# A change to a kernel

A Trainium2 kernel in raw Bass. Each change is traced through the code before it is run; then its result is given, and at the end why.

## The inputs

From the reference program:

~~~python
kernel_name = 'mk_gnn_preln_d1_gnn_r8_5a9f36'
_drawn_inputs = setup_inputs
def setup_inputs(seed: int=0):
    np.random.seed(seed)
    _w = jnp.asarray
    def _rec_inputs():
        import jax
        import jax.numpy as jnp
        _gk = jax.random.key(seed)
        x = -0.000202 + 1 * jax.random.normal(jax.random.fold_in(_gk, 1), (6250, 64), jnp.float32)
        src = jax.random.randint(jax.random.fold_in(_gk, 2), (200000,), 0, 6250, jnp.int32)
        dst = jax.random.randint(jax.random.fold_in(_gk, 3), (200000,), 0, 6250, jnp.int32)
        _o = jnp.argsort(dst, stable=True)
        src = src[_o]
        dst = dst[_o]
        return (x, src, dst)
    x, src, dst = _rec_inputs()
    def _L0_gnn_setup():
        import jax, jax.numpy as jnp
        import numpy as np
        N_NODES = 12500
        N_EDGES = 200000
        D = 64
        def _ngcf_conv(x, W1, W2, src, dst, n_nodes):
            ones = jnp.ones(src.shape[0], dtype=x.dtype)
            deg_out = jnp.clip(jax.ops.segment_sum(ones, src, num_segments=n_nodes), 1.0)
            deg_in = jnp.clip(jax.ops.segment_sum(ones, dst, num_segments=n_nodes), 1.0)
            norm = jax.lax.rsqrt(deg_out[src] * deg_in[dst])
            h_src = x[src]
            h_dst = x[dst]
            msg = (h_src @ W1 + h_src * h_dst @ W2) * norm[:, None]
            agg = jax.ops.segment_sum(msg, dst, num_segments=n_nodes)
            return x @ W1 + agg
        key = jax.random.key(seed)
        ks = jax.random.split(key, 8)
        s = 1.0 / np.sqrt(D)
        return {'x': jax.random.normal(ks[0], (N_NODES, D), dtype=jnp.float32), 'edge_src': jax.random.randint(ks[1], (N_EDGES,), 0, N_NODES, dtype=jnp.int32), 'edge_dst': jax.random.randint(ks[2], (N_EDGES,), 0, N_NODES, dtype=jnp.int32), 'W1_1': jax.random.normal(ks[3], (D, D), dtype=jnp.float32) * s, 'W2_1': jax.random.normal(ks[4], (D, D), dtype=jnp.float32) * s, 'W1_2': jax.random.normal(ks[5], (D, D), dtype=jnp.float32) * s, 'W2_2': jax.random.normal(ks[6], (D, D), dtype=jnp.float32) * s}
    _L0_gnn_all = _L0_gnn_setup()
    _L0_gnn_in = {k: v for k, v in _L0_gnn_all.items() if k in ('W1_1', 'W2_1', 'W1_2', 'W2_2')}
    del _L0_gnn_all
    return {'x': x, 'src': src, 'dst': dst, 'L0_gnn_W1_1': _L0_gnn_in['W1_1'], 'L0_gnn_W2_1': _L0_gnn_in['W2_1'], 'L0_gnn_W1_2': _L0_gnn_in['W1_2'], 'L0_gnn_W2_2': _L0_gnn_in['W2_2']}
def setup_inputs(seed=0):
    import zlib
    import numpy as np
    out = dict(_drawn_inputs(seed))
    spreads = {}
    factors = {}
    for name, (base, spread) in spreads.items():
        noise = np.random.default_rng([zlib.crc32(name.encode()), seed]).standard_normal(out[name].shape)
        drawn = base * np.exp(spread * noise) if base else spread * noise
        out[name] = jnp.asarray(drawn.astype(out[name].dtype))
    for name, factor in factors.items():
        out[name] = (out[name] * factor).astype(out[name].dtype)
    return out
~~~

## The kernel

This version passes the check below. Parts that the changes do not touch are left out, as marked.

~~~python
from contextlib import ExitStack
import concourse.bass as bass
from concourse import mybir
from concourse.alu_op_type import AluOpType as ALU
FP32 = mybir.dt.float32
BF16 = mybir.dt.bfloat16
FP16 = mybir.dt.float16
FP8 = mybir.dt.float8e4
FP8E5 = mybir.dt.float8e5
I32 = mybir.dt.int32
U32 = mybir.dt.uint32
I16 = mybir.dt.int16
U16 = mybir.dt.uint16
ACT = mybir.ActivationFunctionType
AX = mybir.AxisListType
NODES, D, EDGES = 6250, 64, 200000
P, Q = 125, 50
BLOCKS = 49
WORDS = 16
PERWORD = 8
GROUPS = BLOCKS * WORDS
TILES, ROWS = 7, 112
PER_TILE = BLOCKS // TILES
SPAN = 384
STEPS = SPAN // 128
# ... lines 26 to 28 left out
SROWS = EDGES // ROWLEN
SAMPLES = ROWLEN // GRAIN
LASTBEGIN = (EDGES - SPAN) // GRAIN
LOS_RING = 3
HOT_RING = 4
SAVED_RING = 2
EARLY_TILES = 4
EPS = 1e-5
UNIT = 2.0 ** -9
# ... lines 38 to 40 left out
SC0 = 2.0 ** 12
PITCH = 130
PIECE = 7
HALF = 8 * (Q - 1)
COLS = HALF + Q - 1
UNITS = 2 * BLOCKS
USTEPS = BSTEPS // 2
# ... lines 48 to 52 left out
EARLY = 26
LATE = 40
class Kit:
    pass
class Chain:
    def __init__(self, eng, sem):
        self.eng, self.sem, self.n = eng, sem, 0
    def __call__(self, ins):
        self.n += 1
        ins.then_inc(self.sem, 1)
# ... lines 63 to 66 left out
def node_rows(dram, s, b0, b1):
    rows = 32
    if b1 == BLOCKS and b0 == BLOCKS - 1:
        rows = len(range(128 * b0 + s, NODES, 4))
    return bass.AP(dram.tensor, dram.offset + (128 * b0 + s) * D, [[4 * D, rows], [128 * D, b1 - b0], [1, D]]), rows
def gnn(nc, x, src, dst, w1_1, w2_1, w1_2, w2_2, out):
    weights = (w1_1, w2_1, w1_2, w2_2)
    with ExitStack() as ctx:
        flag = ctx.enter_context(nc.sbuf_tensor("flag", [1, 1], I32))
# ... lines 76 to 81 left out
def fast_path(nc, c, x, src, dst, weights, out, flag):
    def sb(name, shape, dt):
        return c.enter_context(nc.sbuf_tensor(name, shape, dt))
    def ps(name, shape, dt=FP32):
        return c.enter_context(nc.psum_tensor(name, shape, dt))
    def sem(name):
        return c.enter_context(nc.semaphore(name))
    stab = nc.dram_tensor("samples", [SROWS, SAMPLES], I32, kind="Internal").ap()
    rtab = nc.dram_tensor("rows_table", [ROWS, 3, SPAN], FP16, kind="Internal").ap()
# ... lines 91 to 93 left out
    words = sb("words", [128, BLOCKS, Q, WORDS], U16)
    x_sb = sb("x_sb", [128, BLOCKS, D], FP32)
    h = sb("h", [128, BLOCKS, D], FP32)
    late = sb("late", [128, BLOCKS * PITCH], FP16)
    los = sb("los", [128, LOS_RING, BSTEPS, 128], BF16)
    hots = sb("hots", [128, HOT_RING, USTEPS, Q - 1], FP16)
# ... lines 100 to 115 stand in the diff
    group0 = sb("group0", [ROWS, TILES], FP32)
    offset = sb("offset", [ROWS, TILES], FP32)
    before = sb("before", [ROWS, TILES], FP32)
    begin = sb("begin", [ROWS, TILES], FP32)
    begin_i = sb("begin_i", [ROWS, TILES], U32)
# ... lines 121 to 127 left out
    stats = sb("stats", [128, BLOCKS, 6], FP32)
# ... lines 129 to 134 left out
    power = sb("power", [128, 1], FP32)
    scale1 = sb("scale1", [128, 1], FP32)
    unscale1 = sb("unscale1", [128, 1], FP32)
# ... lines 138 to 150 stand in the diff
        at = t * 4 * SPAN if t < EARLY_TILES else (BLOCKS - 9 + 2 * (t - EARLY_TILES)) * Q * WORDS
        home = late if t < EARLY_TILES else flat_words
        fine.append(home[0:ROWS, at:at + 4 * SPAN].bitcast(I32).rearrange("p (k e) -> p k e", k=2))
    parts1 = late[:].rearrange("p (q c) -> p q c", c=PITCH)
    los_flat = los[:].rearrange("p a s c -> p (a s c)")
    los_1, los_2 = los_flat[:, BSTEPS * 128:2 * BSTEPS * 128], los_flat[:, 2 * BSTEPS * 128:]
    dst_i = los_2[0:SROWS, 0:2 * ROWLEN].bitcast(I32)
    later = los_2[0:SROWS, 2 * ROWLEN:2 * ROWLEN + GROUPS]
    first = los_2[0:SROWS, 2 * ROWLEN + GROUPS:2 * ROWLEN + 3 * GROUPS].bitcast(FP32)
    window = los_1[0:ROWS, 0:2 * TILES * SAMPLES].bitcast(I32).rearrange("p (t e) -> p t e", t=TILES)
    samples = los_1[0:SROWS, 2 * TILES * SAMPLES:2 * (TILES + 1) * SAMPLES].bitcast(I32)
    junk = los_1[0:ROWS, 2 * (TILES + 1) * SAMPLES:(3 * TILES + 2) * SAMPLES].rearrange("p (t e) -> p t e", t=TILES)
    words_late = flat_words[:, (BLOCKS - 3) * Q * WORDS:].bitcast(FP32)
    wabs = words_late[:, 448:512]
    norms = words_late[:, 512:640]
    of_v = words_late[0:96, 640:640 + 3 * (Q - 1)].rearrange("p (k v) -> p k v", k=3)
    parts0 = los_flat[:, 0:BLOCKS * PITCH].bitcast(FP16).rearrange("p (q c) -> p q c", c=PITCH)
# ... lines 168 to 175 stand in the diff
    work_f = work[:].bitcast(FP32)
    s_hi = [work_f[:, i * D:(i + 1) * D] for i in range(2)]
    s_sum = [work_f[:, (2 + i) * D:(3 + i) * D] for i in range(2)]
    g1 = [work_f[:, (4 + i) * D:(5 + i) * D] for i in range(2)]
    pair = [work_f[:, (6 + 2 * i) * D:(8 + 2 * i) * D].rearrange("p (k f) -> p k f", k=2) for i in range(2)]
    pair_t = [work_f[:, (10 + 2 * i) * D:(12 + 2 * i) * D] for i in range(2)]
    slab = [ps(f"slab{i}", [128, 512]) for i in range(2)]
    diff = [ps(f"diff{i}", [128, 2, 512]) for i in range(2)]
    turn_t = ps("turn_t", [128, 512])
    iota_bank = ps("iota_bank", [128, 512])
    bound_ps = turn_t[:, 3 * 128:3 * 128 + D]
# ... lines 187 to 193 stand in the diff
    dst_in = sem("dst_in")
    consts = sem("consts")
    samples_ready = sem("samples_ready")
# ... lines 197 to 217 left out
    words_copied = sem("words_copied")
    hist_added = sem("hist_added")
    turned = sem("turned")
    keys_ready = sem("keys_ready")
    los_ready = sem("los_ready")
    slab_ready = sem("slab_ready")
    slab_saved = sem("slab_saved")
# ... lines 225 to 232 left out
    pool_steps = sem("pool_steps")
    stats_ready = sem("stats_ready")
    normed = sem("normed")
# ... lines 236 to 241 stand in the diff
    tile_ready = sem("tile_ready")
    acc_ready = sem("acc_ready")
    hi_saved = sem("hi_saved")
    s_ready = sem("s_ready")
    clip_ready = sem("clip_ready")
    root_ready = sem("root_ready")
# ... lines 248 to 251 left out
    z_used = sem("z_used")
    g1_ready = sem("g1_ready")
    hi1_ready = sem("hi1_ready")
# ... lines 255 to 259 left out
    POSITIONS = 2 * BLOCKS
    BEGIN = {t: UPT * (t - 1) - 8 for t in range(2, TILES)}
    DECODE = {u0 + after: (t, step) for t, u0 in BEGIN.items() for step, after in enumerate((0, 1, 2, 8, 9))}
# ... lines 263 to 267 left out
    STATS, PER_BLOCK = 11, 5
    MOMENTS = {38: 0, 39: 1, 40: 2}
# ... lines 270 to 275 stand in the diff
    def pairs_of(u):
        return (STEPS * (u + 1) + 1) // 2
    def pairs_beside(u):
        first = 3 * (u // 2) + 4
        return [m for m in ((first, first + 1) if u % 2 == 0 else (first + 2,)) if m < UNITS * STEPS // 2]
    with nc.Block() as block:
        @block.sync
        def _(sp):
# ... lines 284 to 294 left out
            for layer in range(2):
                for k in range(2):
                    sp.dma_start(wt[k * D:(k + 1) * D, layer], weights[2 * layer + k]).then_inc(w_in, 16)
            sp.wait_ge(stack_zeroed, 1)
            sp.wait_ge(rows_ready, 1)
            for j in range(PER_TILE):
                for k in range(3):
                    sp.dma_start(stack[32 * k:32 * k + 16, 0, j], rows[16 * j:16 * j + 16, k]).then_inc(first_in[j], 16)
            for t in range(1, TILES):
                sp.wait_ge(rows_ready, t + 1)
                sp.dma_start(rtab, rows[:]).then_inc(rows_out, 16)
# ... lines 306 to 321 left out
        def _(pool):
            nc.gpsimd.iota(first, [[PERWORD, GROUPS]], base=0, channel_multiplier=0,
                           allow_small_or_imprecise_dtypes=True).then_inc(consts, 1)
            nc.gpsimd.iota(group0[:], [[PERWORD * ROWS, TILES]], base=0, channel_multiplier=PERWORD,
# ... lines 326 to 331 left out
            nc.gpsimd.iota(word_no[:], [[1, WORDS]], base=0, channel_multiplier=0,
                           allow_small_or_imprecise_dtypes=True).then_inc(consts, 1)
            nc.gpsimd.memset(identb[:], 0.0).then_inc(consts, 1)
            nc.gpsimd.memset(ident[:], 0.0).then_inc(consts, 1)
# ... lines 336 to 342 stand in the diff
            def find_window(t):
                nc.gpsimd.indirect_dma_start(
                    out=window[:, t, :], out_offset=None, in_=stab,
                    in_offset=bass.IndirectOffsetOnAxis(ap=row_i[:, t:t + 1], axis=0)).then_inc(
                        window_in[min(t, 1)], 16)
            def fetch(t, k):
                nc.gpsimd.indirect_dma_start(
                    out=fine[t][:, k], out_offset=None, in_=(src_rows, dst_rows)[k],
# ... lines 351 to 360 stand in the diff
            p = Chain(pool, pool_steps)
            def decode(t, step):
                sources, targets = fine[t][:, 0], fine[t][:, 1]
                if step == 0:
                    pool.wait_ge(fine_in[t], 32)
                    pool.wait_ge(rows_ready, t)
                    p(nc.gpsimd.tensor_scalar(q_i, sources, -63.5, 1.0 / 128, ALU.add, ALU.mult))
                elif step == 1:
                    p(nc.gpsimd.tensor_scalar(q_rows[:], q_i, -float(MID), 1.0, ALU.add, ALU.mult))
                elif step == 2:
                    nc.gpsimd.tensor_scalar(place, targets, offset[:, t:t + 1], 2048.0, ALU.add,
                                            ALU.mult).then_inc(place_ready, 1)
                elif step == 3:
                    pool.wait_ge(exact_ready, t - 1)
                    p(nc.gpsimd.tensor_tensor(out=rows[:, 1], in0=q_rows[:], in1=rows[:, 0], op=ALU.mult))
                else:
                    nc.gpsimd.tensor_tensor(out=rows[:, 2], in0=q_rows[:], in1=rows[:, 1],
                                            op=ALU.mult).then_inc(rows_ready, 1)
            def moments(n):
                mean_e, mean_o = stats[:, :, 1], stats[:, :, 4]
                if n == 0:
                    pool.wait_ge(stats_ready, BLOCKS)
                    p(nc.gpsimd.tensor_tensor(out=neg_mean[:], in0=mean_e, in1=mean_o, op=ALU.add))
                    p(nc.gpsimd.tensor_tensor(out=spread[:, 0], in0=mean_e, in1=mean_o, op=ALU.subtract))
# ... lines 385 to 387 left out
                else:
                    p(nc.gpsimd.tensor_tensor(out=spread[:, 1], in0=stats[:, :, 2], in1=stats[:, :, 5], op=ALU.add))
                    p(nc.gpsimd.tensor_scalar(spread[:, 0], spread[:, 0], D / 4.0, 0.0, ALU.mult, ALU.add))
                    nc.gpsimd.tensor_tensor(out=var[:], in0=spread[:, 0], in1=spread[:, 1],
                                            op=ALU.add).then_inc(var_ready, 1)
            def apply_norm(step, i):
                qs = slice(i * PIECE, (i + 1) * PIECE)
# ... lines 395 to 433 left out
        def _(dve):
# ... lines 435 to 468 left out
            def decode_early(t):
# ... lines 470 to 476 left out
                nc.vector.scalar_tensor_tensor(p_rows[:], q_i, -128.0, sources, ALU.mult, ALU.add).then_inc(p_saved, 1)
# ... lines 478 to 482 left out
            def weigh(t):
                dve.wait_ge(place_ready, t - 1)
                dve.wait_ge(turned, t)
                nc.vector.scalar_tensor_tensor(p_rows[:], q_i, -128.0, fine[t][:, 0], ALU.mult, ALU.add).then_inc(p_saved, 1)
                dve.wait_ge(rows_out, 16 * (t - 1))
                nc.vector.scalar_tensor_tensor(rows[:, 0].bitcast(U16), place, 8 * 2048.0, place, ALU.is_le,
                                               ALU.mult).then_inc(exact_ready, 1)
            def low_hots(b):
                steps = slice(b * BSTEPS, (b + 1) * BSTEPS)
                dve.wait_ge(keys_ready, b // PER_TILE + 1)
                if b >= LOS_RING:
                    dve.wait_ge(slab_ready, 2 * (b - LOS_RING + 1))
                key = keys[:, steps, :].unsqueeze(2).to_broadcast([128, BSTEPS, 64, 2])
                val = (iota_ps.rearrange("e (v t) -> e v t", t=2).unsqueeze(1)
                       .to_broadcast([128, BSTEPS, 64, 2]))
                nc.vector.tensor_tensor(out=los[:, b % LOS_RING].rearrange("e s (v t) -> e s v t", t=2),
                                        in0=key, in1=val, op=ALU.is_equal).then_inc(los_ready, 1)
            def norm_stats(b):
                if b == STATS:
                    dve.wait_ge(x_in, 16 * 8)
                for q in range(PER_BLOCK * (b - STATS), min(PER_BLOCK * (b - STATS + 1), BLOCKS)):
                    if q >= 0:
                        nc.vector.bn_stats(stats[:, q], x_sb[:, q]).then_inc(stats_ready, 1)
# ... lines 506 to 508 left out
            def second_scale():
                dve.wait_ge(bound_ready, 1)
                nc.vector.tensor_reduce(out=bound[:], in_=bound_ps, axis=AX.X, op=ALU.max).then_inc(bound_read, 1)
                dve.wait_ge(bound_read, 1)
                v(nc.vector.tensor_scalar(bound[:], bound[:], 2.0 ** -60, None, ALU.max))
                v(nc.vector.tensor_scalar(power[:].bitcast(I32), bound[:].bitcast(I32), 0x7F800000, None,
                                          ALU.bitwise_and))
                v(nc.vector.tensor_scalar(scale1[:].bitcast(I32), power[:].bitcast(I32), -1.0, float(254 << 23),
                                          ALU.mult, ALU.add))
# ... lines 518 to 529 stand in the diff
                        ins = nc.vector.tensor_scalar(to, packed, 2 * s, 0x03030303, ALU.logical_shift_right,
                                                      ALU.bitwise_and)
                ins.then_inc(tile_ready, 1)
            find_begin(0, 1)
            decode_early(0)
            for b in range(BLOCKS):
# ... lines 536 to 540 left out
                if b in WEIGH_BESIDE:
                    weigh(WEIGH_BESIDE[b])
                if b == FIRST_SCALE:
                    first_scale()
                if b == SECOND_SCALE:
                    second_scale()
                norm_stats(b)
# ... lines 548 to 585 stand in the diff
                dve.wait_ge(hi_saved, n + 1)
                if n < BLOCKS:
                    dve.wait_ge(root_ready, n + 1)
# ... lines 589 to 595 stand in the diff
                                            ALU.max).then_inc(clip_ready, 1)
                dve.wait_ge(s_ready, n + 1)
                nc.vector.tensor_tensor(out=pair[a][:, 1], in0=s_sum[a], in1=h[:, b], op=ALU.mult)
                if n < BLOCKS:
                    dve.wait_ge(clip_ready, n + 1)
                nc.vector.scalar_tensor_tensor(pair[a][:, 0], h[:, b], root[:, b:b + 1], s_sum[a],
                                               ALU.mult, ALU.add).then_inc(pair_ready, 1)
                if n < BLOCKS:
                    v(nc.vector.reciprocal(rdi[:, b:b + 1], root[:, b:b + 1]))
                    v(nc.vector.tensor_tensor(out=rdi_sc1[:, b:b + 1], in0=rdi[:, b:b + 1], in1=rdo_sc1[:, b:b + 1],
                                              op=ALU.mult))
            def finish(n):
                b, a = n % BLOCKS, n % 2
                dve.wait_ge(z_ready, n + 1)
                if n < BLOCKS:
                    if n >= 2:
                        dve.wait_ge(hi1_ready, n - 1)
                    nc.vector.tensor_scalar(g1[a], turn_z[a][:, 0:D], rdi_sc1[:, b:b + 1], 0.0,
                                            ALU.mult, ALU.max).then_inc(g1_ready, 1)
                    dve.wait_ge(hi1_ready, n + 1)
                    nc.vector.tensor_tensor(out=parts1[:, b, D:2 * D], in0=g1[a], in1=parts1[:, b, 0:D],
                                            op=ALU.subtract).then_inc(parts1_ready, 1)
# ... lines 618 to 626 stand in the diff
                                            op=ALU.add).then_inc(totals_ready, 1)
                if n == BLOCKS + 4:
                    dve.wait_ge(totals_summed, 1)
                    v(nc.vector.tensor_scalar(checks[:], sum_ps[0:1, 0:2], float(EDGES), None, ALU.is_equal))
                    v(nc.vector.tensor_tensor(out=flag[:], in0=checks[:, 0:1], in1=checks[:, 1:2], op=ALU.mult))
                if n < POSITIONS:
# ... lines 633 to 640 stand in the diff
            for t in range(TILES):
                ins = nc.tensor.matmul(row_ps[0:ROWS, t:t + 1], later[:, t * ROWS:(t + 1) * ROWS], onesb[0:SROWS],
                                       start=True, stop=True)
            ins.then_inc(rows_counted, 1)
            def turn(t):
# ... lines 646 to 650 left out
                for j in range(STEPS):
                    ins = nc.tensor.matmul(turn_t[:, j * ROWS:(j + 1) * ROWS], p_rows[:, j * 128:(j + 1) * 128],
                                           identb[0:ROWS, 0:ROWS], start=True, stop=True)
                ins.then_inc(turned, 1)
            def weigh_hots(m):
                if m >= 2:
                    pe.wait_ge(weights_ready, m - 1)
                for bank, (u, k) in enumerate(slots(m)):
# ... lines 659 to 664 left out
                    ins = nc.tensor.matmul(diff[m % 2][:, bank, 0:HALF],
                                           stack[0:80, t % 2, j, k * 128:(k + 1) * 128],
                                           select[0:80, i * HALF:(i + 1) * HALF], start=True, stop=True)
                ins.then_inc(diff_ready, 1)
            def products(u):
                if u >= 2:
                    pe.wait_ge(slab_saved, u - 1)
                pe.wait_ge(weights_ready, pairs_of(u))
                pe.wait_ge(los_ready, u // 2 + 1)
                mine = slab[u % 2][:]
                for step in range(USTEPS):
                    group = step // STEPS
                    to = bass.AP(mine.tensor, mine.offset, [mine.ap[0], [(group + 1) * BLOCKS, 2], [1, BLOCKS]])
                    pairs = hots[:, u % HOT_RING, step].bitcast(FP8E5).rearrange("e (v k) -> e k v", k=2)
                    ins = nc.tensor.matmul(to, los[:, u // 2 % LOS_RING, u % 2 * USTEPS + step], pairs,
                                           start=(step == 0), stop=(step == USTEPS - 1), skip_group_check=True)
                ins.then_inc(slab_ready, 1)
# ... lines 682 to 686 left out
            for u in range(UNITS):
# ... lines 688 to 694 left out
                if u == BOUND:
                    pe.wait_ge(wabs_ready, 1)
                    pe.wait_ge(consts, 14)
# ... lines 698 to 704 stand in the diff
                if n >= 2:
                    pe.wait_ge(t_saved, n - 1)
                nc.tensor.transpose(t_ps[a][:, 0:128], pair[a].rearrange("p k f -> p (k f)"),
                                    ident[:]).then_inc(t_ready, 1)
            def weigh(n):
                a = n % 2
                pe.wait_ge(t_saved, n + 1)
                if n >= 2:
                    if n - 2 < BLOCKS:
                        pe.wait_ge(z_used, n - 1)
                    else:
                        pe.wait_ge(y_ready, n - 1 - BLOCKS)
# ... lines 717 to 741 stand in the diff
                                         stop=True).then_inc(totals_summed, 1)
                ins.then_inc(acc_ready, 1)
            turn_pair(POSITIONS - 1)
            weigh(POSITIONS - 1)
        @block.scalar
        def _(act):
            def save_keys(t):
                act.wait_ge(turned, t + 1)
                to = keys[:, t * ROWS * STEPS:(t + 1) * ROWS * STEPS, :].rearrange("e (i j) d -> e j i d", j=STEPS)
                nc.scalar.activation(to, turn_t[:, 0:STEPS * ROWS].rearrange("e (j i) -> e j i", j=STEPS)
                                     .unsqueeze(3).to_broadcast([128, STEPS, ROWS, 2]), ACT.Copy).then_inc(keys_ready, 1)
            def save_weights(m):
                act.wait_ge(diff_ready, m + 1)
                (u, k), (u1, k1) = slots(m)
                if u1 >= HOT_RING:
                    act.wait_ge(slab_ready, u1 - HOT_RING + 1)
                to = hots[:, u % HOT_RING, k]
                step = ((u1 - u) * USTEPS + k1 - k) * BLOCKS
                nc.scalar.activation(bass.AP(to.tensor, to.offset, [to.ap[0], [step, 2], [STEPS * BLOCKS, 8], [1, BLOCKS]]),
                                     diff[m % 2][:, :, 0:HALF].rearrange("p i (g v) -> p i g v", v=BLOCKS),
                                     ACT.Relu, scale=BOTH / EDGE_UNIT).then_inc(weights_ready, 1)
            def save_words(u):
                act.wait_ge(slab_ready, u + 1)
                if u // 2 >= SAVED_RING:
                    act.wait_ge(words_copied, u // 2 - SAVED_RING + 1)
                    act.wait_ge(hist_added, u // 2 - SAVED_RING + 2)
                nc.scalar.activation(saved[:, u // 2 % SAVED_RING, u % 2], slab[u % 2][:, 0:COLS], ACT.Copy,
                                     bias=MAGIC).then_inc(slab_saved, 1)
# ... lines 770 to 772 left out
            for u in range(UNITS):
# ... lines 774 to 776 left out
                    save_keys(KEYS_AFTER[u])
                if u == STD_AFTER:
                    act.wait_ge(var_ready, 1)
# ... lines 780 to 792 stand in the diff
            def save_t(n):
                act.wait_ge(t_ready, n + 1)
# ... lines 795 to 824 stand in the diff
        return c.enter_context(nc.sbuf_tensor(name, shape, dt))
    def ps(name, shape, c=c, dt=FP32):
        return c.enter_context(nc.psum_tensor(name, shape, dt))
    def sem(name, c=c):
        return c.enter_context(nc.semaphore(name))
    kit.sb, kit.ps, kit.sem = sb, ps, sem
# ... lines 831 to 838 left out
    kit.rdo = sb("e_rdo", [128, Q], FP32)
    kit.rdi = sb("e_rdi", [128, Q], FP32)
    h, wt, ident = kit.h, kit.wt, kit.ident
    with ExitStack() as c1:
# ... lines 843 to 852 left out
        with nc.Block() as block:
# ... lines 854 to 866 left out
            def _(dve):
# ... lines 868 to 872 left out
                nc.vector.tensor_tensor(out=h[0:P], in0=h[0:P], in1=mean[:].unsqueeze(2).to_broadcast([P, Q, D]),
                                        op=ALU.add).then_inc(centred, 1)
                dve.wait_ge(squared, 1)
                v(nc.vector.tensor_reduce(out=var[:], in_=sq[:], axis=AX.X, op=ALU.add))
                nc.vector.tensor_scalar(var[:], var[:], 1.0 / D, EPS, ALU.mult, ALU.add).then_inc(var_ready, 1)
# ... lines 878 to 885 left out
            def _(act):
# ... lines 887 to 889 left out
                nc.scalar.activation(var[:], var[:], ACT.Sqrt).then_inc(std_ready, 1)
    return kit
def general_path(nc, kit):
    x_v, out_v, src, dst = kit.x_v, kit.out_v, kit.src, kit.dst
    sb, ps, sem, tally = kit.sb, kit.ps, kit.sem, kit.tally
    ident, ones, wt, h, rdo, rdi = kit.ident, kit.ones, kit.wt, kit.h, kit.rdo, kit.rdi
    TILES = EDGES // P
    gtab = nc.dram_tensor("g_table", [NODES, D], FP32, kind="Internal").ap()
    stab = nc.dram_tensor("s_table", [NODES + P, D], FP32, kind="Internal").ap()
    with ExitStack() as c:
# ... lines 900 to 914 left out
        rows = sb("e_rows", [P, D], FP32, c)
        sums = sb("e_sums", [P, D], FP32, c)
# ... lines 917 to 936 left out
        def scatter(name, to, gather):
            with ExitStack() as c1:
# ... lines 939 to 950 left out
                with nc.Block() as block:
                    @block.sync
                    def _(sp):
# ... lines 954 to 958 left out
                        with sp.Fori(0, TILES) as t:
# ... lines 960 to 962 left out
                            sp.dma_start(to_row[:], to.rearrange("(t p) -> t p", p=P)[bass.ds(t, 1), :]
                                         .to_broadcast([P, P])).then_inc(indices, 16)
# ... lines 965 to 972 left out
                    def _(pool):
                        pool.wait_ge(tables, 32 if gather else 16)
                        pool.sem_inc(tile_free, 1)
                        with pool.Fori(0, TILES) as t:
                            if gather:
                                wait_alone(pool, indices, t * PER_TILE + PER_TILE, tally)
                                nc.gpsimd.indirect_dma_start(
                                    out=rows[:], out_offset=None, in_=gtab,
                                    in_offset=bass.IndirectOffsetOnAxis(ap=from_i[:], axis=0)).then_inc(gathered, 16)
                            wait_alone(pool, put_ready, t + 1, tally)
                            wait_alone(pool, sums_ready, t + 1, tally)
                            nc.gpsimd.indirect_dma_start(
                                out=stab, out_offset=bass.IndirectOffsetOnAxis(ap=put[:], axis=0), in_=sums[:],
                                in_offset=None, compute_op=ALU.add).then_inc(scattered, 16)
# ... lines 987 to 989 left out
                    def _(dve):
                        with dve.Fori(0, TILES) as t:
# ... lines 992 to 1002 left out
                            nc.vector.tensor_tensor(out=gap[:], in0=spare[:], in1=to_f[:],
                                                    op=ALU.subtract).then_inc(index_steps, 1)
                            wait_alone(dve, index_steps, t * 4 + 4, tally)
                            nc.vector.scalar_tensor_tensor(put[:], gap[:], repeats[:], to_f[:], ALU.mult,
                                                           ALU.add).then_inc(put_ready, 1)
                            wait_alone(dve, added, t + 1, tally)
                            nc.vector.tensor_copy(sums[:], sums_ps[:, 0:D]).then_inc(sums_ready, 1)
# ... lines 1010 to 1029 left out
        for n, (to, r) in enumerate(((src, rdo), (dst, rdi))):
            scatter(f"e_deg{n}", to, False)
            with nc.Block() as block:
                @block.vector
                def _(dve):
                    nc.vector.tensor_scalar(r[0:P], s[:, :, 0], 1.0, None, ALU.max).then_inc(clipped, 1)
                    dve.wait_ge(rooted, n + 1)
                    nc.vector.reciprocal(r[0:P], r[0:P]).then_inc(inverted, 1)
                    dve.wait_ge(inverted, n + 1)
                @block.scalar
                def _(act):
                    act.wait_ge(clipped, n + 1)
                    nc.scalar.activation(r[0:P], r[0:P], ACT.Sqrt).then_inc(rooted, 1)
        for layer in range(2):
            with nc.Block() as block:
                @block.vector
                def _(dve):
                    nc.vector.tensor_tensor(out=g[:], in0=h[0:P], in1=rdo[0:P].unsqueeze(2).to_broadcast([P, Q, D]),
                                            op=ALU.mult).then_inc(made, 1)
                    dve.wait_ge(made, layer + 1)
            scatter(f"e_s{layer}", dst, True)
            with ExitStack() as c1:
                x_in = sem(f"e_x_in{layer}", c1) if layer == 1 else None
                y_ready = sem(f"e_y_ready{layer}", c1) if layer == 1 else None
                y_out = sem(f"e_y_out{layer}", c1) if layer == 1 else None
                with nc.Block() as block:
                    @block.vector
                    def _(dve):
                        with dve.Fori(0, Q) as q:
# ... lines 1059 to 1063 left out
                            wait_alone(dve, z_ready, q + layer * Q + 1, tally)
# ... lines 1065 to 1067 left out
                            wait_alone(dve, zt_ready, q + layer * Q + 1, tally)
                            nc.vector.tensor_tensor(out=zo[:], in0=z_ps[:, 0:D], in1=zt[:],
                                                    op=ALU.add).then_inc(zo_ready, 1)
                            wait_alone(dve, zo_ready, q + layer * Q + 1, tally)
                            nc.vector.tensor_scalar(h[0:P, col], zo[:].unsqueeze(1), 0.0 if layer == 0 else -3.4e38,
                                                    None, ALU.max).then_inc(h_ready, 1)
                            wait_alone(dve, h_ready, q + layer * Q + 1, tally)
                        if layer == 1:
                            dve.wait_ge(x_in, 16)
                            nc.vector.tensor_tensor(out=h[0:P], in0=h[0:P], in1=g[:], op=ALU.add).then_inc(y_ready, 1)
                    @block.tensor
                    def _(pe):
                        with pe.Fori(0, Q) as q:
                            wait_alone(pe, tri_ready, q + layer * Q + 1, tally)
# ... lines 1082 to 1084 left out
                            wait_alone(pe, tri_t_ready, q + layer * Q + 1, tally)
# ... lines 1086 to 1091 left out
                    def _(act):
                        with act.Fori(0, Q) as q:
                            wait_alone(act, turned, q + layer * Q + 1, tally)
                            nc.scalar.activation(tri_t[:], tri_ps[:, 0:3 * P].rearrange("f (k p) -> f k p", k=3),
                                                 ACT.Copy).then_inc(tri_t_ready, 1)
# ... lines 1097 to 1122 left out
~~~

## The check

Each version is built for the chip and then run in the instruction-level simulator with its race detector on. The run must end, and the outputs must be finite and agree with the reference within bounds. A version can fail by a data race, a semaphore race, a deadlock, NaN or inf, wrong values, a read of memory that it has not written, or a refusal by the build. The simulator fills memory that was never written with NaN and refuses most reads of bytes that still belong to an earlier tile.

## Change 1, to the kernel above

~~~diff
--- before.py
+++ after.py
@@ -100,16 +100,12 @@
     saved = sb("saved", [128, SAVED_RING, 2, COLS], FP32)
     mixed = sb("mixed", [128, KEYLEN + STACKLEN], BF16)
     work = sb("work", [128, 4 * SPAN], I32)
-    p_rows = sb("p_rows_sb", [ROWS, SPAN], BF16)
-    q_rows = sb("q_rows", [ROWS, SPAN], FP16)
-    rows = sb("rows", [ROWS, 3, SPAN], FP16)
-    select = sb("select", [96, WORDS * (Q - 1)], FP16)
+    early = sb("early", [128, 2 * Q * 32], FP16)
     part_i = sb("part_i", [96, 1], I32)
     part_f = sb("part_f", [96, 1], FP32)
     word_no = sb("word_no", [96, WORDS], FP32)
     mask = sb("mask", [96, WORDS], FP32)
     hist = sb("hist", [128, 2, Q - 1], I32)
-    degrees = sb("degrees", [128, Q - 1], I32)
     last = sb("last", [SROWS, 1], FP32)
     row_f = sb("row_f", [ROWS, TILES], FP32)
     row_i = sb("row_i", [ROWS, TILES], U32)
@@ -138,13 +134,14 @@
     rdo = sb("rdo", [128, BLOCKS], FP32)
     rdo_sc0 = sb("rdo_sc0", [128, BLOCKS], FP32)
     rdo_sc1 = sb("rdo_sc1", [128, BLOCKS], FP32)
-    deg_in = sb("deg_in", [128, BLOCKS], FP32)
-    root_in = sb("root_in", [128, BLOCKS], FP32)
-    root = sb("root", [128, BLOCKS], FP32)
-    rdi = sb("rdi", [128, BLOCKS], FP32)
-    rdi_sc1 = sb("rdi_sc1", [128, BLOCKS], FP32)
     totals = sb("totals", [128, 2], FP32)
     checks = sb("checks", [1, 2], FP32)
+    rows = early[0:ROWS, 0:3 * SPAN].rearrange("p (k e) -> p k e", k=3)
+    p_rows = early[0:ROWS, 3 * SPAN:4 * SPAN].bitcast(BF16)
+    q_rows = early[0:ROWS, 4 * SPAN:5 * SPAN]
+    select = early[0:96, 5 * SPAN:5 * SPAN + WORDS * (Q - 1)]
+    of_stats = stats[:].rearrange("p b s -> p (b s)")
+    deg_in, root_in, root, rdi, rdi_sc1, degrees = [of_stats[:, i * BLOCKS:(i + 1) * BLOCKS] for i in range(6)]
     flat_words = words[:].rearrange("p b q w -> p (b q w)")
     fine = []
     for t in range(TILES):
@@ -168,8 +165,9 @@
     scaled = los_flat[:, 128 * 64:128 * 64 + 2 * BLOCKS * D].bitcast(FP32).rearrange("p (q f) -> p q f", f=D)
     keys = mixed[:, 0:KEYLEN].rearrange("p (s t) -> p s t", t=2)
     stack = mixed[:, KEYLEN:KEYLEN + STACKLEN].bitcast(FP16).rearrange("p (a j e) -> p a j e", a=2, j=PER_TILE)
-    tiles = mixed[:, 0:Q * 128].bitcast(FP8).rearrange("p (a q c) -> p a q c", a=2, c=128)
-    tile_words = mixed[:, 0:Q * 128].bitcast(I32).rearrange("p (a q c) -> p a q c", a=2, c=32)
+    tile_homes = [mixed[:, i * Q * 64:(i + 1) * Q * 64] for i in range(2)] + [early[:]]
+    tiles = [home.bitcast(FP8).rearrange("p (q c) -> p q c", c=128) for home in tile_homes]
+    tile_words = [home.bitcast(I32).rearrange("p (q c) -> p q c", c=32) for home in tile_homes]
     q_i = work[0:ROWS, 0:SPAN]
     p_i = work[0:ROWS, SPAN:2 * SPAN]
     place = work[0:ROWS, 2 * SPAN:3 * SPAN].bitcast(FP32)
@@ -187,7 +185,7 @@
     row_ps = diff[1][:, 1, 0:TILES]
     iota_pairs = iota_bank[:, 0:64]
     iota_ps = iota_pairs.bitcast(BF16)
-    acc = [diff[0][:, i] for i in range(2)]
+    acc = [diff[0][:, 0], diff[0][:, 1], iota_bank]
     turn_z = [diff[1][:, i] for i in range(2)]
     t_ps = [turn_t, slab[0]]
     sum_ps = slab[1]
@@ -236,6 +234,8 @@
     h_ready = sem("h_ready")
     deg_ready = sem("deg_ready")
     deg_rooted = sem("deg_rooted")
+    deg_summed = sem("deg_summed")
+    rdo_ready = sem("rdo_ready")
     scaled_ready = sem("scaled_ready")
     hi0_ready = sem("hi0_ready")
     parts0_ready = sem("parts0_ready")
@@ -270,6 +270,10 @@
     STD_AFTER, STD_BESIDE = 42, 25
     APPLY = 51
     NORM = {APPLY + 3 * i: (i % 2, i // 2) for i in range(2 * (BLOCKS // PIECE))}
+    PIECES = ((0, 3), (3, 7), (7, 14), (14, 21), (21, 28), (28, 35), (35, 42), (42, 49))
+    TOGETHER = 3
+    TURNS = {3: {20: 0}, 4: {9: 1, 26: 2}, 5: {9: 3, 26: 4}}
+    WEIGHS = {3: {40: 0}, 4: {18: 1, 40: 2}, 5: {18: 3, 40: 4}}
     STORES = ((0, 16), (16, 32), (32, 42), (42, 48), (48, 49))
     def slots(m):
         return [((2 * m + i) // STEPS, (2 * m + i) % STEPS) for i in range(2)]
@@ -336,7 +340,7 @@
             pool.wait_ge(consts, 8)
             nc.gpsimd.affine_select(out=identb[:], in_=identb[:], compare_op=ALU.not_equal, fill=1.0,
                                     base=0, pattern=[[-1, 128]], channel_multiplier=1).then_inc(consts, 1)
-            nc.gpsimd.memset(hist[:].bitcast(FP32), -(2.0 ** -53)).then_inc(hist_added, 1)
+            nc.gpsimd.memset(hist[:].bitcast(FP32), -(2.0 ** 97)).then_inc(hist_added, 1)
             nc.gpsimd.memset(words[:, :, Q - 1:Q, :], 0).then_inc(consts, 1)
             pool.wait_ge(row_ready, 1)
             pool.wait_ge(samples_out, 32)
@@ -351,10 +355,11 @@
                     in_offset=bass.IndirectOffsetOnAxis(ap=begin_i[:, t:t + 1], axis=0)).then_inc(fine_in[t], 16)
             def keep_words(b):
                 pool.wait_ge(slab_saved, 2 * b + 2)
-                pool.wait_ge(hist_added, b + 1)
                 both = saved[:, b % SAVED_RING]
-                nc.gpsimd.tensor_tensor(out=hist[:], in0=hist[:], in1=both[:, :, 0:Q - 1].bitcast(I32),
-                                        op=ALU.add).then_inc(hist_added, 1)
+                if b < BLOCKS - 1:
+                    pool.wait_ge(hist_added, b + 1)
+                    nc.gpsimd.tensor_tensor(out=hist[:], in0=hist[:], in1=both[:, :, 0:Q - 1].bitcast(I32),
+                                            op=ALU.add).then_inc(hist_added, 1)
                 low = both[:, :, Q - 1:COLS].bitcast(U16).rearrange("p i (w q k) -> p q i w k", w=8, k=2)
                 nc.gpsimd.tensor_scalar(words[:, b, 0:Q - 1, :].rearrange("p q (i w) -> p q i w", i=2), low[:, :, :, :, 0],
                                         1.0, 0.0, ALU.mult, ALU.add).then_inc(words_copied, 1)
@@ -518,12 +523,14 @@
                 v(nc.vector.tensor_scalar(scale1[:], scale1[:], 2.0 ** 14, None, ALU.mult))
                 v(nc.vector.tensor_scalar(unscale1[:], power[:], 2.0 ** -14 / UNIT, None, ALU.mult))
             def unpack(n):
-                if n >= 2:
-                    dve.wait_ge(acc_ready, n - 1)
+                if n >= 3:
+                    dve.wait_ge(acc_ready, n - 2)
+                if 3 <= n < BLOCKS:
+                    dve.wait_ge(words_copied, n + 1)
                 packed = words[:, n % BLOCKS].rearrange("p q w -> p (q w)").bitcast(I32).rearrange(
                     "p (q w) -> p q w", w=WORDS // 2)
                 for s in range(4):
-                    to = tile_words[:, n % 2, :, 8 * s:8 * s + 8]
+                    to = tile_words[n % 3][:, :, 8 * s:8 * s + 8]
                     if s == 0:
                         ins = nc.vector.tensor_scalar(to, packed, 0x03030303, None, ALU.bitwise_and)
                     else:
@@ -548,38 +555,43 @@
                 if b == STD_BESIDE:
                     dve.wait_ge(std_ready, 1)
                     nc.vector.reciprocal(rstd[:], std[:]).then_inc(rstd_ready, 1)
-            dve.wait_ge(words_copied, 2)
+            dve.wait_ge(words_copied, 3)
             dve.wait_ge(los_ready, BLOCKS)
             dve.wait_ge(diff_ready, UNITS * STEPS // 2)
-            unpack(0)
-            unpack(1)
-            dve.wait_ge(hist_added, BLOCKS + 1)
-            v(nc.vector.tensor_tensor(out=degrees[:], in0=hist[:, 0], in1=hist[:, 1], op=ALU.add))
-            nc.vector.tensor_scalar(rdo[:], degrees[:], 1.0, None, ALU.max).then_inc(deg_ready, 1)
+            for n in range(TOGETHER):
+                unpack(n)
+            dve.wait_ge(hist_added, BLOCKS)
+            nc.vector.tensor_tensor(out=rdo[:], in0=hist[:, 0], in1=hist[:, 1], op=ALU.add).then_inc(deg_summed, 1)
+            dve.wait_ge(deg_summed, 1)
+            dve.wait_ge(slab_ready, UNITS - 1)
+            nc.vector.tensor_tensor(out=degrees, in0=rdo[:], in1=slab[0][:, 0:Q - 1], op=ALU.add).then_inc(deg_summed, 1)
+            dve.wait_ge(deg_summed, 2)
+            dve.wait_ge(slab_ready, UNITS)
+            nc.vector.tensor_tensor(out=degrees, in0=degrees, in1=slab[1][:, 0:Q - 1], op=ALU.add).then_inc(deg_summed, 1)
+            dve.wait_ge(deg_summed, 3)
+            nc.vector.tensor_scalar(rdo[:], degrees, 1.0, None, ALU.max).then_inc(deg_ready, 1)
             nc.vector.memset(parts0[:, :, 128:129], 1.0 / UNIT)
-            nc.vector.tensor_reduce(out=totals[:, 0:1], in_=degrees[:], axis=AX.X, op=ALU.add)
             dve.wait_ge(deg_rooted, 1)
-            v(nc.vector.reciprocal(rdo[:], rdo[:]))
-            v(nc.vector.tensor_scalar(rdo_sc0[:], rdo[:], SC0, None, ALU.mult))
+            nc.vector.reciprocal(rdo_sc0[:], rdo[:]).then_inc(rdo_ready, 1)
+            dve.wait_ge(rdo_ready, 1)
             dve.wait_ge(normed, BLOCKS // PIECE)
             def scaled_piece(i):
-                qs = slice(i * PIECE, (i + 1) * PIECE)
-                nc.vector.scalar_tensor_tensor(scaled[:, qs], h[:, qs], 0.0,
-                                               rdo_sc0[:, qs].unsqueeze(2).to_broadcast([128, PIECE, D]),
-                                               ALU.max, ALU.mult).then_inc(scaled_ready, 1)
+                qs = slice(*PIECES[i])
+                nc.vector.tensor_tensor(out=scaled[:, qs], in0=h[:, qs],
+                                        in1=rdo_sc0[:, qs].unsqueeze(2).to_broadcast([128, qs.stop - qs.start, D]),
+                                        op=ALU.mult).then_inc(scaled_ready, 1)
             def low_piece(i):
-                qs = slice(i * PIECE, (i + 1) * PIECE)
+                qs = slice(*PIECES[i])
                 dve.wait_ge(hi0_ready, i + 1)
-                nc.vector.tensor_tensor(out=parts0[:, qs, D:2 * D], in0=scaled[:, qs], in1=parts0[:, qs, 0:D],
-                                        op=ALU.subtract).then_inc(parts0_ready, 1)
-            PIECES = BLOCKS // PIECE
+                nc.vector.scalar_tensor_tensor(parts0[:, qs, D:2 * D], scaled[:, qs], 0.0, parts0[:, qs, 0:D],
+                                               ALU.max, ALU.subtract).then_inc(parts0_ready, 1)
             scaled_piece(0)
-            for i in range(1, PIECES):
+            for i in range(1, len(PIECES)):
                 scaled_piece(i)
                 low_piece(i - 1)
-            low_piece(PIECES - 1)
-            dve.wait_ge(words_copied, BLOCKS)
-            nc.vector.tensor_scalar(rdo_sc1[:], rdo[:], scale1[:, 0:1], None, ALU.mult)
+            low_piece(len(PIECES) - 1)
+            v(nc.vector.tensor_scalar(rdo[:], rdo_sc0[:], 1.0 / SC0, None, ALU.mult))
+            v(nc.vector.tensor_scalar(rdo_sc1[:], rdo[:], scale1[:, 0:1], None, ALU.mult))
             def sums(n):
                 b, a = n % BLOCKS, n % 2
                 unscale = 1.0 / (SC0 * UNIT) if n < BLOCKS else unscale1[:, 0:1]
@@ -589,7 +601,7 @@
                     dve.wait_ge(h_ready, n + 1)
                 if n >= 2:
                     dve.wait_ge(t_ready, n - 1)
-                nc.vector.scalar_tensor_tensor(s_sum[a], acc[a][:, D:2 * D], unscale, s_hi[a],
+                nc.vector.scalar_tensor_tensor(s_sum[a], acc[n % 3][:, D:2 * D], unscale, s_hi[a],
                                                ALU.mult, ALU.add).then_inc(s_ready, 1)
                 if n < BLOCKS:
                     nc.vector.tensor_scalar(root[:, b:b + 1], root_in[:, b:b + 1], 1.0, None,
@@ -618,9 +630,20 @@
                 else:
                     nc.vector.scalar_tensor_tensor(x_sb[:, b], turn_z[a][:, 0:D], rdi[:, b:b + 1], x_sb[:, b],
                                                    ALU.mult, ALU.add).then_inc(y_ready, 1)
-            for n in range(POSITIONS + 1):
-                if n > 0:
-                    finish(n - 1)
+            unpack(3)
+            sums(0)
+            nc.vector.tensor_reduce(out=totals[:, 0:1], in_=degrees, axis=AX.X, op=ALU.add)
+            unpack(4)
+            sums(1)
+            finish(0)
+            sums(2)
+            unpack(5)
+            finish(1)
+            sums(3)
+            finish(2)
+            unpack(6)
+            for n in range(TOGETHER + 1, POSITIONS + 1):
+                finish(n - 1)
                 if n == BLOCKS:
                     dve.wait_ge(root_ready, BLOCKS)
                     nc.vector.tensor_reduce(out=totals[:, 1:2], in_=deg_in[:], axis=AX.X,
@@ -633,8 +656,8 @@
                     if n >= BLOCKS:
                         dve.wait_ge(z_used, min(n - BLOCKS + 1, BLOCKS))
                     sums(n)
-                    if n + 2 < POSITIONS:
-                        unpack(n + 2)
+                    if n + 3 < POSITIONS:
+                        unpack(n + 3)
         @block.tensor
         def _(pe):
             pe.wait_ge(later_ready, 1)
@@ -698,7 +721,7 @@
                     nc.tensor.matmul(bound_ps, norms, wabs, start=True, stop=True).then_inc(bound_ready, 1)
                 if u in TURN_AFTER:
                     turn(TURN_AFTER[u])
-            pe.wait_ge(slab_saved, UNITS)
+            pe.wait_ge(los_ready, BLOCKS)
             def turn_pair(n):
                 a = n % 2
                 pe.wait_ge(pair_ready, n + 1)
@@ -717,25 +740,33 @@
                         pe.wait_ge(z_used, BLOCKS)
                 nc.tensor.matmul(turn_z[a][:, 0:D], pair_t[a], wt[:, n // BLOCKS], start=True,
                                  stop=True).then_inc(z_ready, 1)
-            for n in range(POSITIONS):
-                a, layer = n % 2, n // BLOCKS
+            pe.wait_ge(tile_ready, TOGETHER)
+            for i in range(len(PIECES) + 1):
+                pe.wait_ge(parts0_ready, min(i + 1, len(PIECES)))
+                for n, (q0, q1) in ((n, PIECES[i - (n == 2)]) for n in range(TOGETHER) if 0 <= i - (n == 2) < len(PIECES)):
+                    for q in range(q0, q1):
+                        ins = nc.tensor.matmul(acc[n][:, 0:2 * D + 1], tiles[n][:, q], parts0[:, q, 0:2 * D + 1],
+                                               start=(q == 0), stop=(q == BLOCKS - 1))
+                    if q1 == BLOCKS:
+                        ins.then_inc(acc_ready, 1)
+            pe.wait_ge(slab_saved, UNITS)
+            for n in range(TOGETHER, POSITIONS):
+                layer = n // BLOCKS
+                turns, weighs = TURNS.get(n, {EARLY: n - 1}), WEIGHS.get(n, {LATE: n - 1})
                 parts, width = (parts0, 2 * D + 1) if layer == 0 else (parts1, 2 * D)
                 pe.wait_ge(tile_ready, n + 1)
-                if n >= 2:
-                    pe.wait_ge(s_ready, n - 1)
+                pe.wait_ge(s_ready, n - 2)
                 if n == BLOCKS:
                     pe.wait_ge(parts1_ready, BLOCKS - 1)
                 for q in range(BLOCKS):
-                    if n == 0 and q % PIECE == 0:
-                        pe.wait_ge(parts0_ready, q // PIECE + 1)
                     if n == BLOCKS and q == BLOCKS - 1:
                         pe.wait_ge(parts1_ready, BLOCKS)
-                    ins = nc.tensor.matmul(acc[a][:, 0:width], tiles[:, a, q], parts[:, q, 0:width],
+                    ins = nc.tensor.matmul(acc[n % 3][:, 0:width], tiles[n % 3][:, q], parts[:, q, 0:width],
                                            start=(q == 0), stop=(q == BLOCKS - 1))
-                    if n and q == EARLY:
-                        turn_pair(n - 1)
-                    if n and q == LATE:
-                        weigh(n - 1)
+                    if q in turns:
+                        turn_pair(turns[q])
+                    if q in weighs:
+                        weigh(weighs[q])
                     if n == BLOCKS + 2 and q == LATE:
                         pe.wait_ge(totals_ready, 1)
                         nc.tensor.matmul(sum_ps[0:1, 0:2], ones[:], totals[:], start=True,
@@ -780,13 +811,16 @@
                     act.wait_ge(consts, 14)
                     nc.scalar.activation(std[:], var[:], ACT.Sqrt, scale=1.0 / D,
                                          bias=eps[:, 0:1]).then_inc(std_ready, 1)
+                if u < UNITS - 2:
+                    save_words(u)
+            act.wait_ge(deg_ready, 1)
+            nc.scalar.activation(rdo[:], rdo[:], ACT.Sqrt, scale=SC0 ** -2).then_inc(deg_rooted, 1)
+            for i, (q0, q1) in enumerate(PIECES):
+                act.wait_ge(scaled_ready, i + 1)
+                nc.scalar.activation(parts0[:, q0:q1, 0:D], scaled[:, q0:q1], ACT.Relu).then_inc(hi0_ready, 1)
+            act.wait_ge(deg_summed, 3)
+            for u in range(UNITS - 2, UNITS):
                 save_words(u)
-            act.wait_ge(deg_ready, 1)
-            nc.scalar.activation(rdo[:], rdo[:], ACT.Sqrt).then_inc(deg_rooted, 1)
-            for i in range(BLOCKS // PIECE):
-                qs = slice(i * PIECE, (i + 1) * PIECE)
-                act.wait_ge(scaled_ready, i + 1)
-                nc.scalar.activation(parts0[:, qs, 0:D], scaled[:, qs], ACT.Copy).then_inc(hi0_ready, 1)
             def keep_positive(n):
                 act.wait_ge(normed, BLOCKS // PIECE)
                 nc.scalar.activation(h[:, n], h[:, n], ACT.Relu).then_inc(h_ready, 1)
@@ -795,30 +829,43 @@
                 if n >= 2:
                     act.wait_ge(z_ready, n - 1)
                 nc.scalar.activation(pair_t[n % 2], t_ps[n % 2][:, 0:128], ACT.Copy).then_inc(t_saved, 1)
-            for n in range(POSITIONS + 1):
-                if n:
-                    save_t(n - 1)
-                    if n - 1 < BLOCKS:
-                        act.wait_ge(g1_ready, n)
-                        nc.scalar.activation(parts1[:, n - 1, 0:D], g1[(n - 1) % 2], ACT.Copy).then_inc(hi1_ready, 1)
-                        nc.scalar.activation(h[:, n - 1], turn_z[(n - 1) % 2][:, 0:D], ACT.Relu,
-                                             scale=rdi[:, n - 1:n]).then_inc(z_used, 1)
-                if n < POSITIONS:
-                    b, a = n % BLOCKS, n % 2
-                    unscale = 1.0 / (SC0 * UNIT) if n < BLOCKS else unscale1[:, 0:1]
-                    if n == 0:
-                        act.wait_ge(scaled_ready, BLOCKS // PIECE)
-                        keep_positive(0)
-                    act.wait_ge(acc_ready, n + 1)
-                    if n >= 2:
-                        act.wait_ge(s_ready, n - 1)
-                    nc.scalar.activation(s_hi[a], acc[a][:, 0:D], ACT.Copy, scale=unscale).then_inc(hi_saved, 1)
-                    if n < BLOCKS:
-                        nc.scalar.activation(deg_in[:, b:b + 1], acc[a][:, 2 * D:2 * D + 1], ACT.Copy)
-                        nc.scalar.activation(root_in[:, b:b + 1], acc[a][:, 2 * D:2 * D + 1],
-                                             ACT.Sqrt).then_inc(root_ready, 1)
-                    if n + 1 < BLOCKS:
-                        keep_positive(n + 1)
+            def save_layer(n):
+                act.wait_ge(g1_ready, n + 1)
+                nc.scalar.activation(parts1[:, n, 0:D], g1[n % 2], ACT.Copy).then_inc(hi1_ready, 1)
+                nc.scalar.activation(h[:, n], turn_z[n % 2][:, 0:D], ACT.Relu, scale=rdi[:, n:n + 1]).then_inc(z_used, 1)
+            def save_sums(n):
+                b, a = n % BLOCKS, n % 2
+                unscale = 1.0 / (SC0 * UNIT) if n < BLOCKS else unscale1[:, 0:1]
+                if n == 0:
+                    keep_positive(0)
+                act.wait_ge(acc_ready, n + 1)
+                if n >= 2:
+                    act.wait_ge(s_ready, n - 1)
+                nc.scalar.activation(s_hi[a], acc[n % 3][:, 0:D], ACT.Copy, scale=unscale).then_inc(hi_saved, 1)
+                if n < BLOCKS:
+                    nc.scalar.activation(deg_in[:, b:b + 1], acc[n % 3][:, 2 * D:2 * D + 1], ACT.Copy)
+                    nc.scalar.activation(root_in[:, b:b + 1], acc[n % 3][:, 2 * D:2 * D + 1],
+                                         ACT.Sqrt).then_inc(root_ready, 1)
+                if n + 1 < BLOCKS:
+                    keep_positive(n + 1)
+            save_sums(0)
+            save_sums(1)
+            save_t(0)
+            save_sums(2)
+            save_layer(0)
+            save_sums(3)
+            save_t(1)
+            save_layer(1)
+            save_t(2)
+            save_layer(2)
+            for n in range(TOGETHER + 1, POSITIONS + 1):
+                if n < POSITIONS and n == TOGETHER + 1:
+                    save_sums(n)
+                save_t(n - 1)
+                if n - 1 < BLOCKS:
+                    save_layer(n - 1)
+                if n < POSITIONS and n > TOGETHER + 1:
+                    save_sums(n)
 def general_start(nc, c, x, src, dst, weights, out):
     kit = Kit()
     def sb(name, shape, dt, c=c):
~~~

### Trace

1. Hunks in order.
   - Buffers: `early` [128, 3200] FP16 replaces `p_rows`, `q_rows`, `rows`, `select`. `deg_in, root_in, root, rdi, rdi_sc1, degrees` become slices of `stats`.
   - Tiles: three homes, two in `mixed`, one in `early`.
   - PSUM: `acc` gains `iota_bank`.
   - Semaphores `deg_summed`, `rdo_ready`; tables `PIECES`, `TURNS`, `WEIGHS`.
   - Pool: `hist` seed is -(2^97); the last block is not added.
   - DVE: `unpack` has depth 3; degrees take the last block from `slab`; `SC0` moves into the root; relu moves to the split; the order is unrolled.
   - PE: three accumulations are interleaved, then n from 3.
   - ACT: the last two `save_words` move behind the relu pieces; the loop is unrolled.

2. Shapes. A tile home needs 50*128 = 6400 bytes. `early` has 3200*2 = 6400, and each `mixed` slice has 3200 BF16 = 6400. Inside `early`, `select` ends at 1920 + 784 = 2704. `stats` holds 49*6 = 294 floats, exactly 6*49. Removed bytes are 768+768+2304+1568+196+980 = 6584 against 6400 added, so space shrinks.

3. Can `unpack(2)` overwrite `early` while it is still used? Before it come `dve.wait_ge(los_ready, BLOCKS)` and `dve.wait_ge(diff_ready, UNITS * STEPS // 2)`, that is 147, the last read of `select` and `stack`. `p_rows` is read by `turn`, whose keys are needed for the last hots. `rows` leaves by DMA: `first_in` feeds the stack for tile 0, `rows_out` is on the path to later ones, though the reload lines are left out. `q_rows` is read before `rows_ready`. The printed chain covers all four regions.

4. Can the `stats` slices be written while the moments still read them? `degrees` is written after `hist_added` 49, a Pool increment from block 47. The moments run at 38 to 40, and `std_ready` depends on `var_ready`. `deg_in` and the others come later still. Closed by `dve.wait_ge(hist_added, BLOCKS)`.

5. Is the seed right? The old seed -(2^-53) has top bits 256+74 = 330 in units of 2^23, modulo 512. With MAGIC = 2^23 (exponent 150), 49*150 + 330 = 7680 = 15*512. The new seed has 256+224 = 480, and 48*150 + 480 = 7680. Both wrap to zero, leaving the plain count. `hist_added` is 1 + 48 = 49, which is the value waited for. `rdo[:]` takes an I32 sum as FP32; the counts are far below 2^24.

6. Are raw `slab` values usable? The old path added 2^23 and used the low bits as the count, so columns 0:49 hold whole counts. Unit 96 is in `slab[0]`, and `slab_ready` 97 precedes its read; unit 97 is in `slab[1]`, after 98. Each add has one PSUM input. ACT re-reads those banks only after `act.wait_ge(deg_summed, 3)`. PE wrote unit 96 only after `slab_saved` 95, so ACT had left that bank; unit 97 waits for 96 likewise. No two engines meet in a bank.

7. Do `parts0` and `scaled`, which lie over `los`, overwrite a live operand? The old protection through `hist_added` 50 is gone, but `dve.wait_ge(slab_ready, UNITS)` stands before the memset and before `scaled_piece`. That is the completion of the last product.

8. Scales. ACT forms sqrt(deg)/SC0; the reciprocal is SC0/sqrt(deg) in `rdo_sc0`, ordered by `rdo_ready`. `rdo` is rebuilt with 1/SC0. `scaled` may be negative; hi is `ACT.Relu` and low is max(scaled, 0) - hi, the same split as before. `keep_positive(0)` rewrites `h` only after ACT has waited for `scaled_ready` 8, so no `scaled_piece` still reads `h`.

9. Interleaved accumulation. i=0..7 serve n=0,1 and i=1..8 serve n=2; at i=8 the wait is min(9, 8) = 8. Each n covers q 0..48 once with its own start and stop. Could one start clear another's bits? By the Trainium skill's PSUM page, a starting matmul clears bits only in its own 2 KiB bank; these are three banks. `iota_bank` was last read by `low_hots`, covered by `pe.wait_ge(los_ready, BLOCKS)`. `diff` was last read by ACT, and `products(97)` waits `weights_ready` 147. `t_ps[1]` is `slab[0]`, first used after `pe.wait_ge(slab_saved, UNITS)`.

10. Is there a cycle around the moved saves? ACT needs `deg_ready`, `scaled_ready` and `deg_summed` before units 96 and 97. DVE needs `hist_added` 49 (units up to 95), `slab_ready` 98, `normed` 7 and `hi0_ready`. `NORM` keys end at 51+39 = 90, though the Pool loop is left out. PE's group asks only `tile_ready` 3 and `parts0_ready`. `unpack(3)` wants `words_copied` 4. No edge returns.

11. Start of the pipeline.
   - DVE `unpack(3)` needs `acc_ready` 1; `sums(0)` needs `hi_saved` 1; `unpack(4)` needs 2; `sums(1)` follows.
   - PE n=3: `tile_ready` 4, `s_ready` 1; q=20 turns pair 0; q=40 needs `t_saved` 1, from `save_t(0)`, after two `save_sums`.
   - `finish(0)` needs `hi1_ready` 1; ACT does `save_sums(2)` (`acc_ready` 3, `s_ready` 1), then `save_layer(0)`.
   - `sums(2)`, `unpack(5)`. PE n=4: q=9 pair 1, q=18 `t_saved` 2; ACT passes `save_sums(3)` (`acc_ready` 4, `s_ready` 2), then `save_t(1)`.
   - `finish(1)`, `sums(3)`. q=26 turns pair 2 (`pair_ready` 3); q=40 needs `t_saved` 3 and `z_used` 1. `finish(2)`, `unpack(6)` with `acc_ready` 4.
   - PE n=5: q=9 pair 3, q=18 `t_saved` 4, after ACT's `save_sums(4)` with `acc_ready` 5. `finish(3)`, `sums(4)`; q=26 pair 4, q=40 `t_saved` 5.
   Every wait is met.

12. Middle and end. At n=20 PE waits `tile_ready` 21 and `s_ready` 18, so `sums(17)` has left `acc[2]`; ACT's `deg_in` and `root_in` reads come before `root_ready`, which `sums` awaits. `unpack(20)` waits `acc_ready` 18, so tile 17 is consumed. At n=49, `parts1_ready` 48 follows from `finish(47)`, fed by `weigh(47)` at n=48; q=48 wants 49, from `finish(48)`, fed at q=40. `unpack(52)` needs `acc_ready` 50. `unpack(48)` waits `words_copied` 49. `unpack` ends at 97.

13. Two-deep buffers. `s_hi` is guarded by `s_ready` n-1, `pair` by `t_ready` n-1, `pair_t` by `z_ready` n-1, `turn_z` by `z_used` n-1 up to n=50 and by `y_ready` n-50 after that, `g1` by `hi1_ready` n-1. `rdi` is written before `finish(n)`, and ACT reads it after `g1_ready`. `totals[:, 0:1]` is now reduced after `sums(0)`, long before n=51 uses it, and `degrees` is slice 5, untouched by later writers.

14. Weighing: no fault follows from the printed lines. The riskiest new access is `unpack(2)` over `early`, closed by the `diff_ready` wait for 147. Next is the direct read of `slab`, closed by `slab_ready` and `deg_summed`. What remains is in left-out lines, mainly the Pool order and the reload of `stack`. The forecast is a pass.

Verdict before the run: it passes the check (chance of passing: 88 in 100).

### Result

The version passed the check. It also gave the right result on a Trainium2 chip.

## Why change 1 passed

A near version failed with a data race:

~~~text
RaceCondition: Single-core race (core 0)
READ(words) without proper synchronization with prior op WRITE(words) which is Pool instruction #184, but this READ is only synchronized with Pool instructions through #183.
Prior Instruction I-536 :  PL TensorScalarPtr out=[dt.uint16@words_set+37600:[[39200, 128], [1, 784]]] in=[dt.uint16@saved_set+1862:[[3528, 128], [2, 49], [882, 2], [98, 8]], 1, 0] op0=AluOpType.mult reverse0=False op1=AluOpType.add reverse1=False apply_transpose=False is_tensor_scalar_addr=False is_scalar_tensor_tensor=False is_tensor_tensor_scan=False negate_second_output=False  update:S[words_copied]++1
[cut]
~~~

From that version to this one:

~~~diff
--- before.py
+++ after.py
@@ -526,6 +526,6 @@
                 if n >= 3:
                     dve.wait_ge(acc_ready, n - 2)
-                if n == BLOCKS - 1:
-                    dve.wait_ge(words_copied, BLOCKS)
+                if 3 <= n < BLOCKS:
+                    dve.wait_ge(words_copied, n + 1)
                 packed = words[:, n % BLOCKS].rearrange("p q w -> p (q w)").bitcast(I32).rearrange(
                     "p (q w) -> p q w", w=WORDS // 2)
~~~

The easiest break was `unpack(n)` reading `words[:, n]` before Pool wrote it. In `keep_words(b)` the `hist` add comes before the `words` write, and the last block now has no add. So `dve.wait_ge(hist_added, BLOCKS)`, value 49 = 1 + 48, is met by block 47's add and vouches only for `words` through block 46.

The near version's message fits this. Its write starts at element 37600, and one block is 50 × 16 = 800 elements, so it is block 47. The read was ordered only through Pool #183 while the write is #184; #183 is likely block 47's `hist` add. In `unpack`, that version waited on `words_copied` only at `n == BLOCKS - 1`, too late for `unpack(47)`.

Here `if 3 <= n < BLOCKS:` with `dve.wait_ge(words_copied, n + 1)` makes `unpack(47)` wait for 48, and the earlier wait for 3 covers the first three. The kernel before the change waited for `hist_added` 50, whose add follows block 47's write, and then for `words_copied` 49 before its loop.

The deciding rule comes from the code and the message: an increment on a compute instruction vouches for that instruction and the compute instructions before it on its engine, not for the next write.

The trace in hindsight. The forecast was right. Step 12 carries most of the real risk with `words_copied` 49 for `unpack(48)`, and step 10 names `words_copied` 4 for `unpack(3)`. Neither tests block 47, the one block that `hist_added` 49 no longer covers, although step 4 places that increment in block 47. The closing step ranked `unpack(2)` over `early` as riskiest, which is not where the near version broke.

Steps 3 and 10 rested on left-out lines (the reload of `stack`, the Pool loop), and step 5 assumed `MAGIC` = 2^23. The simulator pass settles those doubts for the check, and the chip run gave the right result.

To carry over. When a change drops the last increment of one semaphore that also ordered another buffer, find which write its new final value still follows, and check that each read of a later block comes after a wait that vouches for that block's write, such as one on that buffer's own semaphore.
